# A change to a kernel

A Trainium2 kernel in raw Bass. Each change is traced through the code before it is run; then its result is given, and at the end why.

## The inputs

From the reference program:

~~~python
kernel_name = 'mk_conv_preact_d1_conv_nchw768_r2_e411df'
_drawn_inputs = setup_inputs
def setup_inputs(seed: int=0):
    np.random.seed(seed)
    _w = jnp.asarray
    def _rec_inputs():
        import jax
        import jax.numpy as jnp
        _gk = jax.random.key(seed)
        x = -0.0002221 + 1 * jax.random.normal(jax.random.fold_in(_gk, 1), (32, 384, 32, 32), jnp.float32)
        return x
    x = _rec_inputs()
    def _L0_conv_setup():
        import jax, jax.numpy as jnp
        import numpy as np
        DIM = 384
        HEADS = 12
        B, C, H, W = (32, DIM, 32, 32)
        key = jax.random.key(seed)
        k1, k2, k3, k4 = jax.random.split(key, 4)
        x = jax.random.normal(k1, (B, C, H, W), dtype=jnp.float32)
        scale = 1.0 / np.sqrt(DIM)
        qkv_w = jax.random.normal(k2, (DIM, DIM), dtype=jnp.float32) * scale
        temp = jnp.ones((HEADS, 1), dtype=jnp.float32)
        out_w = jax.random.normal(k3, (DIM, DIM), dtype=jnp.float32) * scale
        out_b = jax.random.normal(k4, (DIM,), dtype=jnp.float32) * 0.01
        return {'x': x, 'qkv_w': qkv_w, 'temp': temp, 'out_w': out_w, 'out_b': out_b}
    _L0_conv_all = _L0_conv_setup()
    _L0_conv_in = {k: v for k, v in _L0_conv_all.items() if k in ('qkv_w', 'temp', 'out_w', 'out_b')}
    del _L0_conv_all
    return {'x': x, 'L0_conv_qkv_w': _L0_conv_in['qkv_w'], 'L0_conv_temp': _L0_conv_in['temp'], 'L0_conv_out_w': _L0_conv_in['out_w'], 'L0_conv_out_b': _L0_conv_in['out_b']}
def setup_inputs(seed=0):
    import zlib
    import numpy as np
    out = dict(_drawn_inputs(seed))
    spreads = {'L0_conv_temp': (1.0, 0.6)}
    factors = {'L0_conv_out_b': 6.263}
    for name, (base, spread) in spreads.items():
        noise = np.random.default_rng([zlib.crc32(name.encode()), seed]).standard_normal(out[name].shape)
        drawn = base * np.exp(spread * noise) if base else spread * noise
        out[name] = jnp.asarray(drawn.astype(out[name].dtype))
    for name, factor in factors.items():
        out[name] = (out[name] * factor).astype(out[name].dtype)
    return out
~~~

## The kernel

This version passes the check below. Parts that the changes do not touch are left out, as marked.

~~~python
from contextlib import ExitStack
import concourse.bass as bass
from concourse import mybir
ALU = mybir.AluOpType
ACT = mybir.ActivationFunctionType
F32 = mybir.dt.float32
F32R = mybir.dt.float32r
AX_X = mybir.AxisListType.X
P = 128
GROUPS = 32
GN_EPS = 1e-5
NORM_FLOOR = 1e-12
SUM_FLOOR = 1e-8
SLOTS = 4
BANK = 512
QUAD = 32
(GN_MEASURED, GN_AGGREGATED, GN_LOGGED, GN_SEEDED, GN_SCALED, GN_RESIDUE, GN_ROOTED, GN_STEPS) = range(1, 9)
MM_AGGREGATED, MM_MEANS, MM_OFFSET, MM_SPREAD, MM_VARIANCES = range(1, 6)
BY_MATMUL = 3
HEADSUM_STEPS = 3
IDLE_TURNS = (6, 4, 8, 15)
SM_SHIFTED, SM_STEPS = 3, 8
ATTENDED = 3 + 4
U_STEPS = ATTENDED + 3
TILE_STEPS = 5
class Image:
    def __init__(self, number, slot):
        self.number, self.slot = number, slot % SLOTS
    def __add__(self, n):
        return Image(self.number + n, self.slot + n)
    def __sub__(self, n):
        return self + -n
    def follows(self, n):
        return not isinstance(self.number, int) or self.number >= n
    def counts(self, each, more=0):
        return self.number * each + more
    def of(self, dram):
        known = isinstance(self.number, int)
        return dram[self.number] if known else dram[bass.ds(self.number, 1)].squeeze(0)
FIRST = Image(0, 0)
def conv_attention(nc, x, qkv_w, temp, out_w, out_b, y):
    B, C, H, W = x.shape
    N = H * W
    HEADS = temp.shape[0]
    D = C // HEADS
    T = C // P
    HPT = P // D
    HALVES = N // BANK
    BLOCKS = N // P
    QUADS = P // QUAD
    PER_GROUP = C // GROUPS // T
# ... lines 52 to 54 left out
    with ExitStack() as ctx:
        def sb(name, shape, dt=F32):
            return ctx.enter_context(nc.sbuf_tensor(name, shape, dt))
        def pb(name, shape):
            return ctx.enter_context(nc.psum_tensor(name, shape, F32))
        def sem(name):
            return ctx.enter_context(nc.semaphore(name))
        X = sb("X", [P, SLOTS, T * N])
        XN = sb("XN", [P, T, N])
        XH = sb("XH", [P, T, N], F32R)
        XL = sb("XL", [P, T, N], F32R)
        WV = sb("WV", [P, 2, T, N])
        WS = sb("WS", [P, 2, T, N])
        UH = sb("UH", [P, T, N], F32R)
        UL = sb("UL", [P, T, N], F32R)
# ... lines 70 to 73 left out
        identity = sb("identity", [P, P])
        head_mask = sb("head_mask", [P, T, QUAD])
        ones = sb("ones", [P, P])
# ... lines 77 to 79 left out
        bias = sb("bias", [P, T])
# ... lines 81 to 93 left out
        residue = sb("residue", [P, 1])
        norm = sb("norm", [P, 2, 2])
        sumsq = sb("sumsq", [P, T])
        inv = sb("inv", [P, 2, T])
        headsum = sb("headsum", [P, T, QUAD])
        smax = sb("smax", [P, BLOCKS])
        SE = sb("SE", [P, BLOCKS, HEADS])
        ssum = sb("ssum", [P, BLOCKS])
        srec = sb("srec", [P, BLOCKS])
        PIT = sb("PIT", [P, T, QUAD + 1])
        PIB = sb("PIB", [P, T, BLOCKS * QUADS, QUAD + 1])
        pick = sb("pick", [P, T, HEADS])
        pi_tot = sb("pi_tot", [P, T])
        dots = sb("dots", [P, 4, T])
        stats_dram = nc.dram_tensor("stats_rows", [P, T * HALVES * 6], F32).ap()
        pi_dram = nc.dram_tensor("pi", [HEADS, BLOCKS * QUADS * (QUAD + 1)], F32).ap()
        acc = pb("acc", [P, T, N])
        scores = pb("scores", [P, BANK])
        ST = scores[:, N // QUADS:2 * N // QUADS].rearrange("p (b h) -> p b h", h=QUAD)
        EX = scores[:, 0:BLOCKS * HEADS].rearrange("p (b h) -> p b h", h=HEADS)
        PI = scores[:, P:P + HEADS * BLOCKS].rearrange("p (h b) -> p h b", h=HEADS)
        small = pb("small", [P, BANK])
        temp_ps = scores[:, C:C + HEADS]
        first_loaded = [sem(f"first_loaded_{t}") for t in range(T)]
        x_loaded = sem("x_loaded")
        y_stored = sem("y_stored")
        w1_loaded = sem("w1_loaded")
        w2_loaded = sem("w2_loaded")
        consts_loaded = sem("consts_loaded")
        masks_step = sem("masks_step")
        w2_mixed = sem("w2_mixed")
# ... lines 125 to 141 left out
        xl_done = sem("xl_done")
        m1_done = sem("m1_done")
        squared = sem("squared")
        w_kept = sem("w_kept")
        headsum_step = sem("headsum_step")
        scores_done = sem("scores_done")
        sm_step = sem("sm_step")
        exp_done = sem("exp_done")
        pi_written = [sem(f"pi_written_{t}") for t in range(T)]
        pi_spread = [sem(f"pi_spread_{t}") for t in range(T)]
        u_step = sem("u_step")
        tile_step = sem("tile_step")
        uh_done = sem("uh_done")
        ul_done = [sem(f"ul_done_{t}") for t in range(T)]
        m2_done = sem("m2_done")
        y_done = sem("y_done")
        def turned(k):
            if k in (T, T + 1):
                return (scores, small)[k - T][:, 0:C]
            bank = k if k < T else T * HALVES - 1
            return acc[:, bank // HALVES, (bank % HALVES) * BANK:(bank % HALVES) * BANK + C]
        raw_w1 = WV[:, 0].rearrange("p t n -> p (t n)")[:, 0:T * C].rearrange("p (t c) -> p t c", t=T)
        raw_w2 = WS[:, 0].rearrange("p t n -> p (t n)")[:, 0:T * C]
        minus_w2 = WV[:, 1].rearrange("p t n -> p (t n)")[:, 0:T * C].rearrange("p (t c) -> p t c", t=T)
        mixed_w2 = WS[:, 1].rearrange("p t n -> p (t n)")[:, 0:T * C]
        def has(j):
            return not isinstance(j.number, int) or 0 <= j.number < B
        def by_tiles(j):
            return not j.follows(1) or has(j) and not has(j + 1)
        def tile_steps(j, t, steps):
            return (T * TILE_STEPS if j.follows(1) else 0) + TILE_STEPS * t + steps
        def scale_of(t):
            return dots[:, 3, t:t + 1]
        def wait_weighed(eng, j, t):
            if by_tiles(j):
                eng.wait_ge(tile_step, tile_steps(j, t, TILE_STEPS))
            else:
                eng.wait_ge(u_step, j.counts(U_STEPS, ATTENDED + t + 1))
        def in_blocks(tile):
            return tile.rearrange("p (b n) -> p b n", n=QUAD)
        def norm_of(j):
            return norm[:, j.slot % 2, 0:1], norm[:, j.slot % 2, 1:2]
        def w_tile(j, t):
            return WV[:, j.slot % 2, t, :]
        def square_tile(j, t):
            return WS[:, j.slot % 2, t, :]
        def x_tile(j, t):
            return X[:, j.slot, t * N:(t + 1) * N]
        def write_stats(eng, j):
            if has(j):
                eng.wait_ge(gn_step, j.counts(GN_STEPS, GN_MEASURED))
                if j.follows(BY_MATMUL + 1):
                    eng.wait_ge(stats_gathered, j.counts(16, -16 * BY_MATMUL))
                eng.dma_start(stats_dram, stats[:].rearrange("p k s -> p (k s)")).then_inc(stats_written, 16)
        def gather_stats(eng, j):
            if has(j):
                eng.wait_ge(gn_step, j.counts(GN_STEPS, GN_AGGREGATED - GN_STEPS))
                eng.wait_ge(stats_written, j.counts(16, 16 - 16 * BY_MATMUL))
                rows = stats_dram.rearrange("(g k) s -> g (k s)", k=PER_GROUP).unsqueeze(1)
                eng.dma_start(gathered[:], rows.to_broadcast([GROUPS, PER_GROUP, PER_GROUP * T * HALVES * 6]))\
                        .then_inc(stats_gathered, 16)
        def pipeline(eng, step, first, last):
            loop_first, loop_end = 2, B - 2
            assert (loop_end - loop_first) % SLOTS == 0
            for i in range(first, loop_first):
                step(Image(i, i))
            with eng.Fori(loop_first, loop_end - SLOTS + 1, SLOTS) as i:
                for k in range(SLOTS):
                    step(Image(i + k, loop_first + k))
            for i in range(loop_end, last + 1):
                step(Image(i, i))
        block = ctx.enter_context(nc.Block())
        @block.sync
        def _(sp):
            def load(j):
                if has(j):
                    if j.follows(2):
                        sp.wait_ge(x_loaded, j.counts(16, -16))
                    sp.dma_start(X[:, j.slot, :], j.of(x_img)).then_inc(x_loaded, 16)
            for t in range(T):
                sp.dma_start(x_tile(FIRST, t), FIRST.of(x_img)[:, t * N:(t + 1) * N]).then_inc(first_loaded[t], 16)
            sp.dma_start(raw_w1, qkv_w.rearrange("(t p) c -> p t c", t=T)).then_inc(w1_loaded, 16)
            sp.dma_start(raw_w2, out_w.rearrange("(p t) o -> p (t o)", t=T)).then_inc(w2_loaded, 16)
            for j in range(1, SLOTS):
                load(Image(j, j))
            def store(j):
                if has(j):
                    sp.wait_ge(y_done, j.counts(T, T))
                    sp.dma_start(j.of(y_img), X[:, j.slot, :]).then_inc(y_stored, 16)
            def store_part(j, begin, end, finished):
                sp.wait_ge(y_done, j.counts(T, finished))
                columns = slice(begin, end)
                sp.dma_start(j.of(y_img)[:, columns], X[:, j.slot, columns]).then_inc(y_stored, 16)
            def spread_pi(j):
                if has(j):
                    sp.wait_ge(sm_step, j.counts(SM_STEPS, SM_STEPS))
                    for t in range(T):
                        rows = pi_dram[t * HPT:(t + 1) * HPT].rearrange("h (b q n) -> q (h b) n", b=BLOCKS, q=QUADS)
                        sp.dma_start(rows, PIT[:, t, :]).then_inc(pi_written[t], 16)
                    for t in range(T):
                        sp.wait_ge(pi_written[t], j.counts(16, 16))
                        heads = pi_dram[t * HPT:(t + 1) * HPT].unsqueeze(0)\
                            .to_broadcast([D, HPT, BLOCKS * QUADS * (QUAD + 1)])
                        sp.dma_start(PIB[:, t].rearrange("p b n -> p (b n)"), heads).then_inc(pi_spread[t], 16)
            def step(i):
                if not i.follows(2):
                    spread_pi(i)
                    return
                store(i - 2)
                if has(i - 2) and has(i + 2):
                    sp.wait_ge(y_stored, (i - 2).counts(16, 16))
                    load(i + 2)
                spread_pi(i)
            step(FIRST)
            step(FIRST + 1)
            write_stats(sp, FIRST + BY_MATMUL)
            gather_stats(sp, FIRST + BY_MATMUL)
            pipeline(sp, step, 2, B)
            last = Image(B - 1, B - 1)
            for t in range(T - 1):
                store_part(last, t * N, (t + 1) * N, t + 1)
            for h in range(HALVES):
                store_part(last, (T - 1) * N + h * BANK, (T - 1) * N + (h + 1) * BANK, T + h)
            sp.wait_ge(y_stored, (B - 1 + T - 1 + HALVES) * 16)
        @block.gpsimd
        def _(pool):
            pool.memset(identity[:], 0.0).then_inc(masks_step, 1)
            pool.memset(head_mask[:], 0.0).then_inc(masks_step, 1)
            pool.wait_ge(masks_step, 2)
            pool.affine_select(out=identity[:], in_=identity[:], compare_op=ALU.not_equal, fill=1.0, base=0,
                               pattern=[[-1, P]], channel_multiplier=1).then_inc(masks_step, 1)
            pool.wait_ge(w2_loaded, 16)
            pool.tensor_copy(mixed_w2.rearrange("p (m d h) -> p m d h", d=D, h=HPT),
                             raw_w2.rearrange("p (m h d) -> p m d h", d=D, h=HPT)).then_inc(w2_mixed, 1)
            def x_lo(j, t):
                if has(j) and j.follows(1):
                    pool.wait_ge(xn_done, j.counts(T, t + 1))
                    pool.wait_ge(xh_done, j.counts(T, t + 1))
                    pool.wait_ge(m1_done, j.counts(T))
                    pool.tensor_tensor(XL[:, t, :], XN[:, t, :], XH[:, t, :].bitcast(F32),
                                       ALU.subtract).then_inc(xl_done, 1)
            def step(i):
                for t in range(T):
                    x_lo(i + 1, t)
            pool.wait_ge(xn_done, T)
            pool.wait_ge(xh_done, T)
            pool.wait_ge(xl_done, T - 1)
            pool.tensor_tensor(XL[:, T - 1, :], XN[:, T - 1, :], XH[:, T - 1, :].bitcast(F32),
                               ALU.subtract).then_inc(xl_done, 1)
            for k in range(T):
                pool.wait_ge(w2_copied, k + 1)
                pool.tensor_tensor(W2L[:, k, :], minus_w2[:, k, :], W2H[:, k, :].bitcast(F32),
                                   ALU.subtract).then_inc(w2_lo, 1)
            step(FIRST)
            pool.wait_ge(tile_step, tile_steps(FIRST, T - 1, TILE_STEPS))
            x_lo(FIRST + 2, 0)
            pool.wait_ge(ul_done[T - 1], 1)
            x_lo(FIRST + 2, 1)
            x_lo(FIRST + 2, 2)
            pipeline(pool, step, 2, B)
        @block.scalar
        def _(act):
            act.dma_start(temp_row[:], temp.rearrange("h a -> a h")).then_inc(consts_loaded, 16)
            act.dma_start(bias[:], out_b.rearrange("(p t) -> p t", t=T)).then_inc(consts_loaded, 16)
            def group_seeds(j):
                if has(j):
                    act.wait_ge(gn_step, j.counts(GN_STEPS, GN_AGGREGATED))
                    act.activation(log_var[:], group_mv[:, 1:2], ACT.Ln, bias=gn_eps[:]).then_inc(gn_step, 1)
                    act.wait_ge(gn_step, j.counts(GN_STEPS, GN_LOGGED))
                    act.activation(seed[:], log_var[:], ACT.Exp, scale=-0.5).then_inc(gn_step, 1)
# ... lines 312 to 314 left out
            def w1_higher():
                for k in range(T):
                    act.wait_ge(weights_turned, k + 1)
                    act.activation(W1H[:, k, :], turned(k), ACT.Copy).then_inc(weights_hi, 1)
            def w2_higher():
                for k in range(T):
                    act.wait_ge(weights_turned, T + k + 1)
                    act.activation(W2H[:, k, :], turned(T + k), ACT.Copy, scale=-1.0).then_inc(weights_hi, 1)
                    act.activation(minus_w2[:, k, :], turned(T + k), ACT.Copy, scale=-1.0).then_inc(w2_copied, 1)
            def u_hi(j, t):
                if has(j):
                    wait_weighed(act, j, t)
                    if j.follows(1):
                        act.wait_ge(m2_done, j.counts(T))
                        act.wait_ge(ul_done[t], j.counts(1))
                    act.activation(UH[:, t, :], w_tile(j, t), ACT.Copy).then_inc(uh_done, 1)
            def square_w(i, t):
                if has(i):
                    act.wait_ge(m1_done, i.counts(T, t + 1))
                    if i.follows(2):
                        act.wait_ge(u_step, i.counts(U_STEPS, t + 1 - 2 * U_STEPS))
                        act.wait_ge(scores_done, i.counts(1, -1))
                    if i.follows(1):
                        act.wait_ge(headsum_step, i.counts(HEADSUM_STEPS))
                    act.activation(square_tile(i, t), acc[:, t, :], ACT.Square,
                                   accum_out=sumsq[:, t:t + 1]).then_inc(squared, 1)
            def keep_w(i, t):
                if has(i):
                    act.wait_ge(m1_done, i.counts(T, t + 1))
                    if not i.follows(2) and i.follows(1):
                        act.wait_ge(w2_lo, T)
                    if i.follows(2):
                        act.wait_ge(uh_done, i.counts(T, t + 1 - 2 * T))
                        act.wait_ge(ul_done[t], i.counts(1, -1))
                    act.activation(w_tile(i, t), acc[:, t, :], ACT.Copy).then_inc(w_kept, 1)
            def normalise(j, t):
                if has(j):
                    rstd_j, shift_j = norm_of(j)
                    act.wait_ge(gn_step, j.counts(GN_STEPS, GN_STEPS))
                    act.wait_ge(xl_done, j.counts(T, t + 1 - T))
                    act.activation(XN[:, t, :], x_tile(j, t), ACT.Identity, bias=shift_j,
                                   scale=rstd_j).then_inc(xn_done, 1)
            def x_hi(j, t):
                if has(j):
                    rstd_j, shift_j = norm_of(j)
                    act.wait_ge(gn_step, j.counts(GN_STEPS, GN_STEPS))
                    if j.follows(1):
                        act.wait_ge(m1_done, j.counts(T))
                        act.wait_ge(xl_done, j.counts(T, t + 1 - T))
                    act.activation(XH[:, t, :], x_tile(j, t), ACT.Identity, bias=shift_j,
                                   scale=rstd_j).then_inc(xh_done, 1)
            def exponentials(i):
                if has(i):
                    act.wait_ge(sm_step, i.counts(SM_STEPS, SM_SHIFTED))
                    act.activation(EX, SE[:], ACT.Exp).then_inc(exp_done, 1)
            def step(i):
                square_w(i, 0)
                keep_w(i, 0)
                u_hi(i - 1, 0)
                square_w(i, 1)
                u_hi(i - 1, 1)
                u_hi(i - 1, 2)
                square_w(i, 2)
                if has(i):
                    group_seeds(i + 1)
                keep_w(i, 1)
                keep_w(i, 2)
                normalise(i + 1, 0)
                x_hi(i + 1, 0)
                exponentials(i)
                normalise(i + 1, 1)
                x_hi(i + 1, 1)
                normalise(i + 1, 2)
                x_hi(i + 1, 2)
                write_stats(act, i + 2)
                gather_stats(act, i + 2)
            def first_steps():
                zero, one, two = FIRST, FIRST + 1, FIRST + 2
                square_w(zero, 0)
                keep_w(zero, 0)
                group_seeds(one)
                square_w(zero, 1)
                square_w(zero, 2)
                keep_w(zero, 1)
                normalise(one, 0)
                keep_w(zero, 2)
                exponentials(zero)
                normalise(one, 1)
                normalise(one, 2)
                square_w(one, 0)
                group_seeds(two)
                keep_w(one, 0)
                square_w(one, 1)
                square_w(one, 2)
                keep_w(one, 1)
                normalise(two, 0)
                u_hi(zero, 0)
                keep_w(one, 2)
                x_hi(two, 0)
                u_hi(zero, 1)
                u_hi(zero, 2)
                exponentials(one)
                for t in range(1, T):
                    normalise(two, t)
                    x_hi(two, t)
            w1_higher()
            for t in range(T):
                x_hi(FIRST, t)
            w2_higher()
            first_steps()
            pipeline(act, step, 2, B)
        @block.tensor
        def _(pe):
            def turn_weights(ks):
                columns1 = raw_w1.rearrange("p o (c k) -> p k o c", k=T)
                columns2 = mixed_w2.rearrange("p (m o c) -> p o m c", m=T, o=T)
                for k in ks:
                    for m in range(T):
                        raw = columns1[:, k, m, :] if k < T else columns2[:, k - T, m, :]
                        if k < T:
                            into = turned(k)[:, m * P:(m + 1) * P].rearrange("p (d h) -> p h d", h=HPT)
                        else:
                            into = turned(k)[:, m * P:(m + 1) * P]
                        last = pe.transpose(into, raw, identity[:])
                    last.then_inc(weights_turned, 1)
            def idle_turns(into, count):
                for _ in range(count):
                    pe.matmul(into, ones[:], ones[:], start=True, stop=True)
            def group_means(j):
                pe.wait_ge(groups_set, 2)
                pe.wait_ge(mm_gn, j.counts(MM_VARIANCES, MM_AGGREGATED))
                pe.matmul(small[:, 0:1], group_mean[:], part_mv[:, 0:1], start=True, stop=True).then_inc(mm_gn, 1)
            def group_variances(j):
                pe.wait_ge(mm_gn, j.counts(MM_VARIANCES, MM_SPREAD))
                pe.matmul(small[:, 1:2], group_mean[:], spread[:], start=True, stop=True).then_inc(mm_gn, 1)
            def term(out, m, left, right, n, k):
                w, r = left[n == 1], right[n == 2]
# ... lines 452 to 464 left out
            def acc_left(j, t):
                pe.wait_ge(y_done, j.counts(T, t + 1))
            def first_product(i, t):
                def before(n, k):
                    if t == 0 and n == 0:
                        pe.wait_ge(xh_done, i.counts(T, k + 1))
                    if t == 0 and n == 2:
                        pe.wait_ge(xl_done, i.counts(T, k + 1))
                if has(i):
                    acc_left(i - 2, t)
                    product(acc[:, t, :], t, (W1H, W1L), (XH, XL), before, {}).then_inc(m1_done, 1)
            def second_product(j, t, inside):
                def before(n, k):
                    if t == 0 and n == 0:
                        pe.wait_ge(uh_done, j.counts(T, k + 1))
                    if t == 0 and n == 2:
                        pe.wait_ge(ul_done[k], j.counts(1, 1))
                pe.wait_ge(squared, (j + 1).counts(T, t + 1))
                pe.wait_ge(w_kept, (j + 1).counts(T, t + 1))
                product(acc[:, t, :], t, (W2H, W2L), (UH, UL), before, inside).then_inc(m2_done, 1)
            def opening_product(i, order, between):
                for t, ns in order:
                    if ns == (0, 1) and i.follows(1):
                        pe.wait_ge(squared, i.counts(T, t + 1 - T))
                        pe.wait_ge(w_kept, i.counts(T, t + 1 - T))
                    for k in range(T):
                        for n in ns:
                            if t == 0 and n == 0:
                                pe.wait_ge(xh_done, i.counts(T, k + 1))
                            if t == 0 and n == 2:
                                pe.wait_ge(xl_done, i.counts(T, k + 1))
                            last = term(acc[:, t, :], t, (W1H, W1L), (XH, XL), n, k)
                        if t == T - 1 and ns == (0, 1):
                            last.then_inc(xh_read, 1)
                        elif ns == (2,) and k == T - 1:
                            last.then_inc(m1_done, 1)
                        for other in between.get((t, ns, k), ()):
                            other()
            def product_by_k(j):
                for k in range(T):
                    pe.wait_ge(uh_done, j.counts(T, k + 1))
                    for t in range(T):
                        if k == 0 and j.follows(1):
                            acc_left(j - 1, t)
                        elif k == 0:
                            pe.wait_ge(squared, (j + 1).counts(T, t + 1))
                            pe.wait_ge(w_kept, (j + 1).counts(T, t + 1))
                        for n in (0, 1):
                            term(acc[:, t, :], t, (W2H, W2L), (UH, UL), n, k)
                for t in range(T):
                    for k in range(T):
                        if t == 0:
                            pe.wait_ge(ul_done[k], j.counts(1, 1))
                        last = term(acc[:, t, :], t, (W2H, W2L), (UH, UL), 2, k)
                    last.then_inc(m2_done, 1)
            def head_sums(i):
                if not has(i):
                    return
                pe.wait_ge(headsum_step, i.counts(HEADSUM_STEPS, HEADSUM_STEPS))
                pe.wait_ge(squared, i.counts(T, T))
                if i.follows(1):
                    pe.wait_ge(sm_step, i.counts(SM_STEPS))
                for t in range(T):
                    for q in range(QUADS):
                        block_q = square_tile(i, t).rearrange("p (b q r) -> p q b r", q=QUADS, r=QUAD)[:, q]
                        last = pe.matmul(scores[q * QUAD:(q + 1) * QUAD, 0:N // QUADS], headsum[:, t, :],
                                         block_q, start=(t == 0), stop=(t == T - 1))
                last.then_inc(scores_done, 1)
            def step(i):
                if not has(i):
                    idle_turns(small[:, P:2 * P], IDLE_TURNS[3])
                    product_by_k(i - 1)
                    return
                first_product(i, 0)
                first_product(i, 1)
                first_product(i, 2)
                second_product(i - 1, 0, {(2, 0): lambda: head_sums(i)})
                second_product(i - 1, 1, {})
                second_product(i - 1, 2, {})
            pe.wait_ge(consts_loaded, 32)
            pe.wait_ge(ones_set, 1)
            pe.matmul(temp_ps, ones[0:1, :], temp_row[0:1, :], start=True, stop=True).then_inc(temp_spread, 1)
            idle_turns(acc[:, T - 1, 0:P], IDLE_TURNS[0])
            group_means(FIRST)
            pe.wait_ge(masks_step, 3)
            pe.wait_ge(w1_loaded, 16)
            turn_weights([0])
# ... lines 552 to 554 left out
            def turn_w2():
                pe.wait_ge(w2_mixed, 1)
                pe.wait_ge(temp_kept, 1)
                pe.wait_ge(gn_step, GN_AGGREGATED)
                turn_weights(range(T, 2 * T))
            hi, lo = (0, 1), (2,)
            pe.wait_ge(weights_lo, T)
            opening_product(FIRST, [(0, hi), (1, hi), (0, lo), (2, hi), (1, lo), (2, lo)],
                            {(0, hi, 2): [turn_w2],
                             (0, lo, 2): [lambda: pe.wait_ge(w2_copied, T)],
                             (2, hi, 0): [lambda: group_means(FIRST + 1)],
                             (2, hi, 2): [lambda: group_variances(FIRST + 1)]})
# ... lines 567 to 577 left out
        def _(dve):
            def at_channels(out, per_head):
                return dve.tensor_tensor(out, head_mask[:, :, 0:HEADS],
                                         per_head.unsqueeze(1).to_broadcast([P, T, HEADS]), ALU.mult)
            dve.memset(ones[:], 1.0).then_inc(ones_set, 1)
            dve.memset(gn_eps[:], GN_EPS).then_inc(ones_set, 1)
            def weights_lower(ks):
                for k in ks:
                    dve.wait_ge(weights_hi, k + 1)
                    dve.scalar_tensor_tensor(W1L[:, k, :], turned(k), 1.0, W1H[:, k, :].bitcast(F32), ALU.mult,
                                             ALU.subtract).then_inc(weights_lo, 1)
            def chain(semaphore, base):
                done = [0]
                def link(instruction, follows=True):
                    done[0] += 1
                    instruction.then_inc(semaphore, 1)
                    if follows:
                        dve.wait_ge(semaphore, base + done[0])
                return link
            def group_stats(j, tiles):
                if not has(j):
                    return
                if j.follows(1):
                    dve.wait_ge(x_loaded, j.counts(16))
                if j.follows(BY_MATMUL + 1) and tiles[0] == 0:
                    dve.wait_ge(stats_written, j.counts(16, -16 * BY_MATMUL))
                for t in tiles:
                    if not j.follows(1):
                        dve.wait_ge(first_loaded[t], 16)
                    for h in range(HALVES):
                        last = dve.bn_stats(stats[:, t * HALVES + h, :], x_tile(j, t)[:, h * BANK:(h + 1) * BANK])
                    if t == T - 1:
                        last.then_inc(gn_step, 1)
            def part_moments(j):
                dve.wait_ge(gn_step, j.counts(GN_STEPS, GN_MEASURED))
                dve.bn_aggr(part_mv[:], stats[:].rearrange("p k s -> p (k s)")).then_inc(mm_gn, 1)
# ... lines 614 to 619 left out
            def moments_kept(j):
                dve.wait_ge(mm_gn, j.counts(MM_VARIANCES, MM_VARIANCES))
                dve.tensor_copy(group_mv[:], small[:, 0:2]).then_inc(gn_step, 1)
            def group_moments(j):
                if has(j):
                    dve.wait_ge(stats_gathered, j.counts(16, 16 - 16 * BY_MATMUL))
                    dve.memset(wait_cell[:], 0.0)
                    dve.bn_aggr(group_mv[:], gathered[:]).then_inc(gn_step, 1)
# ... lines 628 to 647 left out
            def x_hi(j, t):
                rstd_j, shift_j = norm_of(j)
                dve.wait_ge(gn_step, j.counts(GN_STEPS, GN_STEPS))
                dve.wait_ge(xh_read, j.counts(T, t + 1 - T))
                dve.wait_ge(xl_done, j.counts(T, t + 1 - T))
                dve.tensor_scalar(XH[:, t, :], x_tile(j, t), rstd_j, shift_j, ALU.mult, ALU.add).then_inc(xh_done, 1)
            def x_lo(j, t):
                dve.wait_ge(xn_done, j.counts(T, t + 1))
                dve.wait_ge(xh_done, j.counts(T, t + 1))
                dve.tensor_tensor(XL[:, t, :], XN[:, t, :], XH[:, t, :].bitcast(F32), ALU.subtract)\
                    .then_inc(xl_done, 1)
            def head_sum_weights(j):
                if not has(j):
                    return
                link = chain(headsum_step, j.counts(HEADSUM_STEPS))
                dve.wait_ge(squared, j.counts(T, T))
                link(dve.tensor_scalar(inv[:, 0, :], sumsq[:], NORM_FLOOR ** 2, None, ALU.max))
                link(dve.reciprocal(inv[:, 1, :], inv[:, 0, :]))
# ... lines 666 to 679 left out
                                       smax[:].unsqueeze(2).to_broadcast([P, BLOCKS, HEADS]), ALU.subtract),
                     follows=False)
            def softmax_divide(j):
                if not has(j):
                    return
                link = chain(sm_step, j.counts(SM_STEPS, SM_SHIFTED))
                dve.wait_ge(exp_done, j.counts(1, 1))
                link(dve.tensor_reduce(ssum[:], EX, AX_X, ALU.add))
                link(dve.reciprocal(srec[:], ssum[:]))
                link(dve.tensor_tensor(PI.rearrange("p h b -> p b h"), EX,
                                       srec[:].unsqueeze(2).to_broadcast([P, BLOCKS, HEADS]), ALU.mult))
                if j.follows(1):
                    for t in range(T):
                        dve.wait_ge(pi_written[t], j.counts(16))
                link(dve.transpose(PIT[:, :, 0:QUAD], scores[:, P:P + HEADS * BLOCKS]))
                link(dve.tensor_reduce(PIT[:, :, QUAD], PIT[:, :, 0:QUAD], AX_X, ALU.add), follows=False)
            def dot(j, t):
                if has(j):
                    dve.wait_ge(pi_spread[t], j.counts(16, 16))
                    dve.wait_ge(squared, j.counts(T, t + 1))
                    dve.wait_ge(scores_done, j.counts(1, 1))
                    dve.tensor_tensor_reduce(in_blocks(square_tile(j, t)), PIB[:, t, :, 0:QUAD],
                                             in_blocks(square_tile(j, t)), 1.0, 0.0,
                                             ALU.mult, ALU.add, dots[:, 0, t:t + 1]).then_inc(u_step, 1)
            def attention(j, k):
                total, dot_all, both, inverse = pi_tot[:], dots[:, 0], dots[:, 1], dots[:, 2]
                if not has(j):
                    return
                if k > 0:
                    dve.wait_ge(u_step, j.counts(U_STEPS, T + k))
                if k == 0:
                    done = dve.tensor_reduce(total, PIB[:, :, :, QUAD], AX_X, ALU.add)
# ... lines 712 to 715 left out
                else:
                    done = dve.scalar_tensor_tensor(dots[:, 3], total, SUM_FLOOR, inverse, ALU.add, ALU.mult)
                done.then_inc(u_step, 1)
            def weigh(j, t):
                if has(j):
                    dve.wait_ge(u_step, j.counts(U_STEPS, ATTENDED))
                    dve.wait_ge(w_kept, j.counts(T, t + 1))
                    dve.scalar_tensor_tensor(in_blocks(w_tile(j, t)), in_blocks(w_tile(j, t)), dots[:, 3, t:t + 1],
                                             PIB[:, t, :, 0:QUAD], ALU.mult, ALU.mult).then_inc(u_step, 1)
            def attend_tile(j, t):
                total, dot_t, both, inverse = pi_tot[:, t:t + 1], dots[:, 0, t:t + 1], dots[:, 1, t:t + 1], dots[:, 2, t:t + 1]
                base = tile_steps(j, t, 0)
                dot(j, t)
                dve.tensor_reduce(total, PIB[:, t, :, QUAD], AX_X, ALU.add).then_inc(tile_step, 1)
                dve.wait_ge(tile_step, base + 1)
                dve.wait_ge(u_step, j.counts(U_STEPS, t + 1))
                dve.scalar_tensor_tensor(both, total, SUM_FLOOR, dot_t, ALU.add, ALU.add).then_inc(tile_step, 1)
                dve.wait_ge(tile_step, base + 2)
                dve.reciprocal(inverse, both).then_inc(tile_step, 1)
                dve.wait_ge(tile_step, base + 3)
                dve.scalar_tensor_tensor(scale_of(t), total, SUM_FLOOR, inverse, ALU.add, ALU.mult).then_inc(tile_step, 1)
                dve.wait_ge(tile_step, base + 4)
                dve.wait_ge(w_kept, j.counts(T, t + 1))
                dve.scalar_tensor_tensor(in_blocks(w_tile(j, t)), in_blocks(w_tile(j, t)), scale_of(t),
                                         PIB[:, t, :, 0:QUAD], ALU.mult, ALU.mult).then_inc(tile_step, 1)
            def finish_half(j, t, h):
                columns = slice(h * BANK, (h + 1) * BANK)
                dve.wait_ge(m2_done, j.counts(T, t + 1))
                dve.scalar_tensor_tensor(x_tile(j, t)[:, columns], acc[:, t, columns], bias[:, t:t + 1],
                                         x_tile(j, t)[:, columns], ALU.add, ALU.add).then_inc(y_done, 1)
            def last_step(j):
                finish(j - 1, 2)
                for t in range(T):
                    attend_tile(j, t)
                for t in range(T):
                    u_lo(j, t)
                finish(j, 0)
                finish(j, 1)
                for h in range(HALVES):
                    finish_half(j, 2, h)
            def u_lo(j, t):
                if has(j):
                    dve.wait_ge(uh_done, j.counts(T, t + 1))
                    wait_weighed(dve, j, t)
                    if j.follows(1):
                        dve.wait_ge(m2_done, j.counts(T))
                    dve.tensor_tensor(UL[:, t, :], w_tile(j, t), UH[:, t, :].bitcast(F32),
                                      ALU.subtract).then_inc(ul_done[t], 1)
            def finish(j, t):
                if not has(j):
                    return
                dve.wait_ge(m2_done, j.counts(T, t + 1))
                dve.scalar_tensor_tensor(x_tile(j, t), acc[:, t, :], bias[:, t:t + 1], x_tile(j, t),
                                         ALU.add, ALU.add).then_inc(y_done, 1)
            def step(i):
                if not has(i):
                    last_step(i - 1)
                    return
                finish(i - 2, 2)
                for t in range(T):
                    dot(i - 1, t)
                for k in range(4):
                    attention(i - 1, k)
                weigh(i - 1, 0)
                weigh(i - 1, 1)
                weigh(i - 1, 2)
                u_lo(i - 1, 0)
                u_lo(i - 1, 1)
                group_moments(i + 1)
                head_sum_weights(i)
                group_norm(i + 1)
                u_lo(i - 1, 2)
                group_stats(i + 2, [0])
                softmax_shift(i)
                softmax_divide(i)
                group_stats(i + 2, range(1, T))
                finish(i - 1, 0)
                finish(i - 1, 1)
            dve.wait_ge(masks_step, 3)
            dve.tensor_reduce(spans[:], identity[:].rearrange("p (g k) -> p g k", k=PER_GROUP),
                              AX_X, ALU.add).then_inc(groups_set, 1)
            dve.wait_ge(groups_set, 1)
            dve.tensor_scalar(group_mean[:].rearrange("p (g k) -> p g k", k=PER_GROUP),
                              spans[:].unsqueeze(2).to_broadcast([P, P // PER_GROUP, PER_GROUP]),
                              1.0 / PER_GROUP, None, ALU.mult).then_inc(groups_set, 1)
            group_stats(FIRST, range(T))
            part_moments(FIRST)
            def head_columns(t):
                dve.tensor_reduce(head_mask[:, t, t * HPT:(t + 1) * HPT],
                                  identity[:].rearrange("p (d h) -> p h d", h=HPT), AX_X, ALU.add).then_inc(heads_set, 1)
            head_columns(0)
            part_spreads(FIRST)
# ... lines 808 to 813 left out
            dve.wait_ge(temp_kept, 1)
            dve.tensor_reduce(temp_o[:], pick[:], AX_X, ALU.add).then_inc(temp_kept, 1)
            group_norm(FIRST)
            weights_lower(range(T))
# ... lines 818 to 825 left out
            dve.tensor_tensor(head_temp[:], head_mask[:], temp_o[:].unsqueeze(2).to_broadcast([P, T, QUAD]),
                              ALU.mult).then_inc(temp_kept, 1)
            part_spreads(one)
            moments_kept(one)
# ... lines 830 to 856 left out
_INS = ["x", "L0_conv_qkv_w", "L0_conv_temp", "L0_conv_out_w", "L0_conv_out_b"]
def kernel(**inputs):
# ... lines 859 to 864 left out
    for name in _INS:
        a = _np.ascontiguousarray(inputs[name])
        arrays[f"in_{name}"] = a
        args.append(nc.dram_tensor(f"in_{name}", a.shape, _mybir.dt.from_np(a.dtype), kind="ExternalInput").ap())
    shape = arrays["in_x"].shape
    args.append(nc.dram_tensor("out_y", shape, _mybir.dt.float32, kind="ExternalOutput").ap())
# ... lines 871 to 874 left out
~~~

## The check

Each version is built for the chip and then run in the instruction-level simulator with its race detector on. The run must end, and the outputs must be finite and agree with the reference within bounds. A version can fail by a data race, a semaphore race, a deadlock, NaN or inf, wrong values, a read of memory that it has not written, or a refusal by the build. The simulator fills memory that was never written with NaN and refuses most reads of bytes that still belong to an earlier tile. The race detector takes semaphore waits and drains, with what follows from them, as order. Queue order serves between TensorE's matmuls and transposes, except in the row-tile case below; on another engine it does not order a compute instruction's write after an earlier compute instruction's read, whatever the distance. It also counts as data races, when nothing orders them, two engines on one PSUM bank and 32-partition quadrant, reads included; two matmuls from different row tiles of one tiling mode into one bank and quadrant; and two Pool instructions in which different Q7 cores both read or both write the same 16 partitions, the cores being counted from each operand's start partition. A wait on an engine's compute instruction covers its earlier compute instructions. Most reads of SBUF or PSUM bytes last written under another tensor's name are refused, padding included.

## Change 1, to the kernel above

~~~diff
--- before.py
+++ after.py
@@ -18,7 +18,7 @@
 MM_AGGREGATED, MM_MEANS, MM_OFFSET, MM_SPREAD, MM_VARIANCES = range(1, 6)
 BY_MATMUL = 3
 HEADSUM_STEPS = 3
-IDLE_TURNS = (6, 4, 8, 15)
+IDLE_TURNS = (6, 4, 8)
 SM_SHIFTED, SM_STEPS = 3, 8
 ATTENDED = 3 + 4
 U_STEPS = ATTENDED + 3
@@ -100,6 +100,8 @@
         SE = sb("SE", [P, BLOCKS, HEADS])
         ssum = sb("ssum", [P, BLOCKS])
         srec = sb("srec", [P, BLOCKS])
+        pi_part = sb("pi_part", [P, HPT])
+        pi_heads = sb("pi_heads", [P, BLOCKS, HPT])
         PIT = sb("PIT", [P, T, QUAD + 1])
         PIB = sb("PIB", [P, T, BLOCKS * QUADS, QUAD + 1])
         pick = sb("pick", [P, T, HEADS])
@@ -108,11 +110,12 @@
         stats_dram = nc.dram_tensor("stats_rows", [P, T * HALVES * 6], F32).ap()
         pi_dram = nc.dram_tensor("pi", [HEADS, BLOCKS * QUADS * (QUAD + 1)], F32).ap()
         acc = pb("acc", [P, T, N])
-        scores = pb("scores", [P, BANK])
+        spread_ps = pb("spread_ps", [P, 2, BANK])
+        scores = spread_ps[:, 1]
         ST = scores[:, N // QUADS:2 * N // QUADS].rearrange("p (b h) -> p b h", h=QUAD)
         EX = scores[:, 0:BLOCKS * HEADS].rearrange("p (b h) -> p b h", h=HEADS)
         PI = scores[:, P:P + HEADS * BLOCKS].rearrange("p (h b) -> p h b", h=HEADS)
-        small = pb("small", [P, BANK])
+        small = spread_ps[:, 0]
         temp_ps = scores[:, C:C + HEADS]
         first_loaded = [sem(f"first_loaded_{t}") for t in range(T)]
         x_loaded = sem("x_loaded")
@@ -151,6 +154,11 @@
         pi_spread = [sem(f"pi_spread_{t}") for t in range(T)]
         u_step = sem("u_step")
         tile_step = sem("tile_step")
+        tile_held = sem("tile_held")
+        heads_kept = sem("heads_kept")
+        heads_widened = sem("heads_widened")
+        rows_spread = sem("rows_spread")
+        totals_spread = sem("totals_spread")
         uh_done = sem("uh_done")
         ul_done = [sem(f"ul_done_{t}") for t in range(T)]
         m2_done = sem("m2_done")
@@ -168,6 +176,12 @@
             return not isinstance(j.number, int) or 0 <= j.number < B
         def by_tiles(j):
             return not j.follows(1) or has(j) and not has(j + 1)
+        def by_pe(j):
+            return j.follows(1) and by_tiles(j)
+        def pe_spread(j):
+            return 1
+        def rows_moved(j, t, more=0):
+            return j.counts(16, more - (16 if t == 0 and False else 0))
         def tile_steps(j, t, steps):
             return (T * TILE_STEPS if j.follows(1) else 0) + TILE_STEPS * t + steps
         def scale_of(t):
@@ -185,6 +199,10 @@
             return WV[:, j.slot % 2, t, :]
         def square_tile(j, t):
             return WS[:, j.slot % 2, t, :]
+        def wide_part(j):
+            return square_tile(j + 1, 1)[:, 0:P]
+        def wide_heads(j):
+            return square_tile(j + 1, 0)
         def x_tile(j, t):
             return X[:, j.slot, t * N:(t + 1) * N]
         def write_stats(eng, j):
@@ -235,11 +253,12 @@
             def spread_pi(j):
                 if has(j):
                     sp.wait_ge(sm_step, j.counts(SM_STEPS, SM_STEPS))
-                    for t in range(T):
+                    tiles = range(1 if by_pe(j) else 0, T)
+                    for t in tiles:
                         rows = pi_dram[t * HPT:(t + 1) * HPT].rearrange("h (b q n) -> q (h b) n", b=BLOCKS, q=QUADS)
                         sp.dma_start(rows, PIT[:, t, :]).then_inc(pi_written[t], 16)
-                    for t in range(T):
-                        sp.wait_ge(pi_written[t], j.counts(16, 16))
+                    for t in tiles:
+                        sp.wait_ge(pi_written[t], rows_moved(j, t, 16))
                         heads = pi_dram[t * HPT:(t + 1) * HPT].unsqueeze(0)\
                             .to_broadcast([D, HPT, BLOCKS * QUADS * (QUAD + 1)])
                         sp.dma_start(PIB[:, t].rearrange("p b n -> p (b n)"), heads).then_inc(pi_spread[t], 16)
@@ -367,6 +386,13 @@
                 if has(i):
                     act.wait_ge(sm_step, i.counts(SM_STEPS, SM_SHIFTED))
                     act.activation(EX, SE[:], ACT.Exp).then_inc(exp_done, 1)
+            def widen_heads(j):
+                act.wait_ge(heads_kept, pe_spread(j))
+                if j.follows(1):
+                    act.wait_ge(u_step, (j - 1).counts(U_STEPS, 1))
+                act.activation(wide_heads(j).rearrange("p (b d h) -> p b d h", b=BLOCKS, d=D),
+                               pi_heads[:].unsqueeze(2).to_broadcast([P, BLOCKS, D, HPT]), ACT.Copy)\
+                    .then_inc(heads_widened, 1)
             def step(i):
                 square_w(i, 0)
                 keep_w(i, 0)
@@ -422,7 +448,20 @@
                 x_hi(FIRST, t)
             w2_higher()
             first_steps()
-            pipeline(act, step, 2, B)
+            pipeline(act, step, 2, B - 1)
+            last = Image(B - 1, B - 1)
+            widen_heads(last)
+            act.wait_ge(heads_kept, 2)
+            act.wait_ge(u_step, last.counts(U_STEPS, 2 - U_STEPS))
+            act.activation(wide_part(last).rearrange("p (d h) -> p d h", d=D),
+                           pi_part[:].unsqueeze(1).to_broadcast([P, D, HPT]), ACT.Copy).then_inc(heads_widened, 1)
+            u_hi(last, 0)
+            act.wait_ge(m2_done, last.counts(T))
+            act.wait_ge(xl_done, last.counts(T, T))
+            act.wait_ge(m1_done, last.counts(T, T))
+            act.activation(XN[:, 0, :], acc[:, T - 1, :], ACT.Identity, bias=bias[:, T - 1:T]).then_inc(tile_held, 1)
+            u_hi(last, 1)
+            u_hi(last, 2)
         @block.tensor
         def _(pe):
             def turn_weights(ks):
@@ -504,7 +543,9 @@
                 for k in range(T):
                     pe.wait_ge(uh_done, j.counts(T, k + 1))
                     for t in range(T):
-                        if k == 0 and j.follows(1):
+                        if k == 0 and j.follows(1) and t == T - 1:
+                            pe.wait_ge(tile_held, 1)
+                        elif k == 0 and j.follows(1):
                             acc_left(j - 1, t)
                         elif k == 0:
                             pe.wait_ge(squared, (j + 1).counts(T, t + 1))
@@ -530,16 +571,27 @@
                         last = pe.matmul(scores[q * QUAD:(q + 1) * QUAD, 0:N // QUADS], headsum[:, t, :],
                                          block_q, start=(t == 0), stop=(t == T - 1))
                 last.then_inc(scores_done, 1)
+            def spread_totals(j):
+                pe.wait_ge(heads_widened, 2)
+                pe.wait_ge(y_done, (j - 1).counts(T, 1))
+                pe.matmul(acc[:, 0, 0:1], wide_part(j), ones[:, 0:1], start=True, stop=True).then_inc(totals_spread, 1)
+            def spread_heads(j):
+                pe.wait_ge(heads_widened, pe_spread(j))
+                pe.wait_ge(sm_step, j.counts(SM_STEPS, SM_STEPS))
+                for b in range(BLOCKS):
+                    last = pe.transpose(spread_ps[:].rearrange("p k n -> p (k n)")[:, b * P:(b + 1) * P],
+                                        wide_heads(j)[:, b * P:(b + 1) * P], identity[:])
+                last.then_inc(rows_spread, 1)
             def step(i):
                 if not has(i):
-                    idle_turns(small[:, P:2 * P], IDLE_TURNS[3])
                     product_by_k(i - 1)
                     return
+                late = not has(i + 1)
                 first_product(i, 0)
                 first_product(i, 1)
                 first_product(i, 2)
                 second_product(i - 1, 0, {(2, 0): lambda: head_sums(i)})
-                second_product(i - 1, 1, {})
+                second_product(i - 1, 1, {(1, 2): lambda: spread_heads(i), (2, 1): lambda: spread_totals(i)} if late else {})
                 second_product(i - 1, 2, {})
             pe.wait_ge(consts_loaded, 32)
             pe.wait_ge(ones_set, 1)
@@ -686,16 +738,22 @@
                 dve.wait_ge(exp_done, j.counts(1, 1))
                 link(dve.tensor_reduce(ssum[:], EX, AX_X, ALU.add))
                 link(dve.reciprocal(srec[:], ssum[:]))
+                if by_pe(j):
+                    dve.tensor_tensor(pi_heads[:], EX[:, :, 0:HPT],
+                                      srec[:].unsqueeze(2).to_broadcast([P, BLOCKS, HPT]), ALU.mult).then_inc(heads_kept, 1)
+                    dve.wait_ge(heads_kept, 1)
+                    dve.tensor_reduce(pi_part[:], pi_heads[:].rearrange("p b h -> p h b"), AX_X, ALU.add).then_inc(heads_kept, 1)
                 link(dve.tensor_tensor(PI.rearrange("p h b -> p b h"), EX,
                                        srec[:].unsqueeze(2).to_broadcast([P, BLOCKS, HEADS]), ALU.mult))
                 if j.follows(1):
                     for t in range(T):
-                        dve.wait_ge(pi_written[t], j.counts(16))
+                        if j.follows(2) or rows_moved(j, t) > 0:
+                            dve.wait_ge(pi_written[t], rows_moved(j, t))
                 link(dve.transpose(PIT[:, :, 0:QUAD], scores[:, P:P + HEADS * BLOCKS]))
                 link(dve.tensor_reduce(PIT[:, :, QUAD], PIT[:, :, 0:QUAD], AX_X, ALU.add), follows=False)
             def dot(j, t):
                 if has(j):
-                    dve.wait_ge(pi_spread[t], j.counts(16, 16))
+                    dve.wait_ge(pi_spread[t], rows_moved(j, t, 16))
                     dve.wait_ge(squared, j.counts(T, t + 1))
                     dve.wait_ge(scores_done, j.counts(1, 1))
                     dve.tensor_tensor_reduce(in_blocks(square_tile(j, t)), PIB[:, t, :, 0:QUAD],
@@ -722,11 +780,24 @@
                     dve.wait_ge(w_kept, j.counts(T, t + 1))
                     dve.scalar_tensor_tensor(in_blocks(w_tile(j, t)), in_blocks(w_tile(j, t)), dots[:, 3, t:t + 1],
                                              PIB[:, t, :, 0:QUAD], ALU.mult, ALU.mult).then_inc(u_step, 1)
-            def attend_tile(j, t):
+            def attend_tile(j, t, within=()):
                 total, dot_t, both, inverse = pi_tot[:, t:t + 1], dots[:, 0, t:t + 1], dots[:, 1, t:t + 1], dots[:, 2, t:t + 1]
                 base = tile_steps(j, t, 0)
-                dot(j, t)
-                dve.tensor_reduce(total, PIB[:, t, :, QUAD], AX_X, ALU.add).then_inc(tile_step, 1)
+                if t == 0 and by_pe(j):
+                    rows = spread_ps[:].rearrange("p k (b n) -> p (k b) n", n=QUAD)
+                    dve.wait_ge(rows_spread, pe_spread(j))
+                    dve.wait_ge(squared, j.counts(T, t + 1))
+                    dve.tensor_tensor_reduce(in_blocks(square_tile(j, t)), rows, in_blocks(square_tile(j, t)), 1.0, 0.0,
+                                             ALU.mult, ALU.add, dot_t).then_inc(u_step, 1)
+                    total = acc[:, 0, 0:1]
+                    dve.wait_ge(totals_spread, 1)
+                    dve.memset(wait_cell[:], 0.0).then_inc(tile_step, 1)
+                else:
+                    rows = PIB[:, t, :, 0:QUAD]
+                    dot(j, t)
+                    dve.tensor_reduce(total, PIB[:, t, :, QUAD], AX_X, ALU.add).then_inc(tile_step, 1)
+                for other in within:
+                    other()
                 dve.wait_ge(tile_step, base + 1)
                 dve.wait_ge(u_step, j.counts(U_STEPS, t + 1))
                 dve.scalar_tensor_tensor(both, total, SUM_FLOOR, dot_t, ALU.add, ALU.add).then_inc(tile_step, 1)
@@ -736,19 +807,22 @@
                 dve.scalar_tensor_tensor(scale_of(t), total, SUM_FLOOR, inverse, ALU.add, ALU.mult).then_inc(tile_step, 1)
                 dve.wait_ge(tile_step, base + 4)
                 dve.wait_ge(w_kept, j.counts(T, t + 1))
-                dve.scalar_tensor_tensor(in_blocks(w_tile(j, t)), in_blocks(w_tile(j, t)), scale_of(t),
-                                         PIB[:, t, :, 0:QUAD], ALU.mult, ALU.mult).then_inc(tile_step, 1)
+                dve.scalar_tensor_tensor(in_blocks(w_tile(j, t)), in_blocks(w_tile(j, t)), scale_of(t), rows,
+                                         ALU.mult, ALU.mult).then_inc(tile_step, 1)
+            def finish_held(j):
+                dve.wait_ge(tile_held, 1)
+                dve.tensor_tensor(x_tile(j, T - 1), XN[:, 0, :], x_tile(j, T - 1), ALU.add).then_inc(y_done, 1)
             def finish_half(j, t, h):
                 columns = slice(h * BANK, (h + 1) * BANK)
                 dve.wait_ge(m2_done, j.counts(T, t + 1))
                 dve.scalar_tensor_tensor(x_tile(j, t)[:, columns], acc[:, t, columns], bias[:, t:t + 1],
                                          x_tile(j, t)[:, columns], ALU.add, ALU.add).then_inc(y_done, 1)
             def last_step(j):
-                finish(j - 1, 2)
-                for t in range(T):
+                for t in range(1, T):
                     attend_tile(j, t)
                 for t in range(T):
                     u_lo(j, t)
+                finish_held(j - 1)
                 finish(j, 0)
                 finish(j, 1)
                 for h in range(HALVES):
@@ -790,6 +864,8 @@
                 softmax_divide(i)
                 group_stats(i + 2, range(1, T))
                 finish(i - 1, 0)
+                if not has(i + 1):
+                    attend_tile(i, 0)
                 finish(i - 1, 1)
             dve.wait_ge(masks_step, 3)
             dve.tensor_reduce(spans[:], identity[:].rearrange("p (g k) -> p g k", k=PER_GROUP),
~~~

### Trace

1. Hunks in order.
   - `IDLE_TURNS` loses its fourth entry.
   - `pi_part` [128,4] and `pi_heads` [128,8,4] are added in SBUF.
   - `scores` and `small` become banks 1 and 0 of `spread_ps`.
   - Five semaphores are added, and the helpers `by_pe`, `pe_spread`, `rows_moved`, `wide_part`, `wide_heads`.
   - SP skips tile 0 of the last image in `spread_pi`.
   - ACT gains `widen_heads`, ends its pipeline at B-1, and gains a tail that writes `XN[:, 0]`.
   - PE waits on `tile_held` for tile 2, gains `spread_heads` and `spread_totals`, and drops the idle turns.
   - DVE writes `pi_heads` and `pi_part`, runs `attend_tile(31, 0)` in step 31, and uses `finish_held`.

2. Allocation. `acc` is 3 × 1024 fp32, or 6 banks, and `spread_ps` is 2 banks, so the total is 8 as before. SBUF grows by 16 + 128 bytes of data per partition, which is small. `turned(T)` and `turned(T+1)` slice `scores` and `small` as before, each inside one bank. Nothing else named `IDLE_TURNS[3]` among the printed lines.

3. Which image is special? `by_pe(j)` needs `follows(1)` and `by_tiles`. Image 0 gives False, a loop image gives `has(j+1)` True and so False, 31 gives True, and 32 fails `has`. So only 31 changes. `rows_moved(j,t,m)` reduces to `16j+m`. At 31 DVE waits for `pi_written[0]` ≥ 496, which images 0..30 deliver. `pi_spread[1]` and `pi_spread[2]` reach 512. Nobody waits for `pi_spread[0]` at 512, because tile 0 no longer calls `dot`.

4. ACT pipeline. Iterations after the loop are now 30 and 31. The old step 32 did only `u_hi(31, 0..2)`; all its other calls fail `has`. The tail issues those three.

5. Wide buffers. Image 31 has slot 3, so `j+1` has slot 0: `wide_heads` is `WS[:,0,0,:]` and `wide_part` is `WS[:,0,1,0:128]`, formerly image 30's squares. Can ACT overwrite them under a reader? `widen_heads` waits for `u_step` ≥ 301, which is `dot(30,0)`; the second copy waits for 310-8 = 302, which is `dot(30,1)`. Each dot waited for `scores_done` ≥ 31, so `head_sums(30)` has read too. That closes it.

6. `pi_heads` on DVE. It reads `EX[:, :, 0:4]` (PSUM) and `srec` (SBUF), the latter waited for by `link`. `heads_kept` becomes 1 and is waited for, then `pi_part` reduces over b and makes 2. ACT waits for 1 and for 2 before its respective reads. The output view [P,8,32,4] and the broadcast input agree in shape, with three free dimensions.

7. `spread_heads`. PE waits for `heads_widened` ≥ 1 and `sm_step` ≥ 31·8+8 = 256. The shift makes 3 steps and the divide 5, so 256 is the last reduce, after every DVE read of `scores`. ACT's `EX` write precedes it through `exp_done`. Eight fp32 transposes write columns 128b..128b+127; b = 0..3 stay in the first bank and 4..7 in the second. All 1024 columns are written. `small` is last used in the start-up, which the main chain has passed.

8. Is the layout right? Column `d*4+h` of block b holds `pi_heads[p,b,h]`, so the transpose gives partition `(d h)`, column `b*128+p`, with `p = q*32+r`. The old `PIB[:,0]` has partition `(d h)` from the [D, HPT] broadcast and block `b*4+q`, element r. `rows` as `"p k (b n) -> p (k b) n"` gives 32 groups of 32 in the same order. Tile 0 uses heads 0..3. The values match.

9. `spread_totals`. `wide_part` as stationary times a column of ones sums over 128 partitions, with `pi_part` already summed over b: the total per channel. It writes `acc[:,0,0:1]`, bank 0, after `y_done` ≥ 91, which is `finish(30,0)`. ACT's reads of that tile for image 31 ended before `second_product(30,0)`, by its `squared` and `w_kept` waits. Could PE later overwrite or collide on bank 0 while DVE reads `total`? The next writer is `product_by_k(31)`, which first waits for `uh_done` ≥ 94; `u_hi(31,0)` waits for `tile_step` ≥ 20, the weighing of tile 0, after the last read of `total`. Closed.

10. `attend_tile(31,0)`. Base is 15; the memset makes 16, three scalar steps make 19, the weigh 20. `u_step` goes to 311, and `attention(30)` plus the weighs gave 310. Each DVE instruction has at most one PSUM tensor input, within the PSUM rule of the Trainium skill. `square_tile(31,0)` is rewritten after `rows_spread`, a PE increment later than `head_sums(31)`. The writes to `dots[:,3,0]` come after `u_lo(30,t)` waited for the weighs that read it. Banks 6 and 7 have no later PE writer, the idle turns being gone.

11. `XN[:,0]` reuse. ACT waits for `m2_done` ≥ 93 (product 30 tile 2), `xl_done` ≥ 96 (Pool's last XN reads) and `m1_done` ≥ 96. It reads banks 4 and 5; PE enters them only after `tile_held` ≥ 1, and meanwhile writes banks 0 to 3. DVE adds `XN[:,0]` to `x_tile(30,2)` after `tile_held`; bias was added by ACT. `y_done` becomes 93 there, followed by 94..97, so the SP counts hold.

12. Cycle check at the end. DVE passes `finish(30,0)` (m2 91, issued before the hooks), then waits for rows and totals. PE's hooks in `second_product(30,1)` need ACT's two widenings and `y_done` 91, all earlier. ACT's widenings need only `heads_kept` and `dot(30,*)`. PE's next `acc_left(30,1)` needs 92, from DVE after tile 0. ACT issues `u_hi(31,0)` before the held copy and needs no DVE work beyond tile 0 for it. No cycle appears. `product` is partly left out; keys `(1,2)` and `(2,1)` have the form of the existing `(2,0)` hook. If a hook were not called, DVE would hang, but the printed use gives (n, k) over n 0..2 and k 0..2.

13. Weighing. The riskiest access is the total put into `acc` bank 0 between two products; `y_done` ≥ 91 before it and `uh_done` ≥ 94 after it close both sides. The new layouts agree and each new semaphore has one incrementing engine. The forecast is that the version passes, the residual risk lying in unseen `product`.

Verdict before the run: it passes the check (chance of passing: 88 in 100).

### Result

The version passed the check.

## Why change 1 passed

A near version failed with a data race:

~~~text
PsumBankConflict: PSUM bank conflict (core 0): DVE READ(spread_ps) and the earlier Activation READ(spread_ps) both use PSUM bank 6, partitions 0-31, and nothing orders them: the earlier instruction is Activation instruction #636 and engine DVE is only synchronized with Activation instructions through #635.
Prior Instruction I-1193 : ACT Activation wait:S[u_step]>=302 out=[dt.float32@WS_set+1024:[[6144, 128], [1, 1024]], dt.float32@pi_tot_set:[[3, 128], [1, 1]]] in=[dt.float32@spread_ps_set:[[1024, 128], [1, 1024]], 0, 1, 0] func=ActivationFunctionType.Copy  update:S[totals_kept]++1
[cut]
~~~

From that version to this one (the hunks that bear on the fault; 3 others are left out):

~~~diff
--- before.py
+++ after.py
@@ -391,10 +394,4 @@
                                pi_heads[:].unsqueeze(2).to_broadcast([P, BLOCKS, D, HPT]), ACT.Copy)\
                     .then_inc(heads_widened, 1)
-            def totals(j):
-                act.wait_ge(rows_spread, pe_spread(j))
-                if j.follows(1):
-                    act.wait_ge(u_step, (j - 1).counts(U_STEPS, 2))
-                act.activation(square_tile(j + 1, 1), spread_ps[:].rearrange("p k n -> p (k n)"), ACT.Copy,
-                               accum_out=pi_tot[:, 0:1]).then_inc(totals_kept, 1)
             def step(i):
                 square_w(i, 0)
@@ -455,5 +452,8 @@
             last = Image(B - 1, B - 1)
             widen_heads(last)
-            totals(last)
+            act.wait_ge(heads_kept, 2)
+            act.wait_ge(u_step, last.counts(U_STEPS, 2 - U_STEPS))
+            act.activation(wide_part(last).rearrange("p (d h) -> p d h", d=D),
+                           pi_part[:].unsqueeze(1).to_broadcast([P, D, HPT]), ACT.Copy).then_inc(heads_widened, 1)
             u_hi(last, 0)
             act.wait_ge(m2_done, last.counts(T))
@@ -572,4 +572,8 @@
                                          block_q, start=(t == 0), stop=(t == T - 1))
                 last.then_inc(scores_done, 1)
+            def spread_totals(j):
+                pe.wait_ge(heads_widened, 2)
+                pe.wait_ge(y_done, (j - 1).counts(T, 1))
+                pe.matmul(acc[:, 0, 0:1], wide_part(j), ones[:, 0:1], start=True, stop=True).then_inc(totals_spread, 1)
             def spread_heads(j):
                 pe.wait_ge(heads_widened, pe_spread(j))
@@ -588,5 +592,5 @@
                 first_product(i, 2)
                 second_product(i - 1, 0, {(2, 0): lambda: head_sums(i)})
-                second_product(i - 1, 1, {(1, 2): lambda: spread_heads(i)} if late else {})
+                second_product(i - 1, 1, {(1, 2): lambda: spread_heads(i), (2, 1): lambda: spread_totals(i)} if late else {})
                 second_product(i - 1, 2, {})
             pe.wait_ge(consts_loaded, 32)
@@ -738,4 +742,6 @@
                     dve.tensor_tensor(pi_heads[:], EX[:, :, 0:HPT],
                                       srec[:].unsqueeze(2).to_broadcast([P, BLOCKS, HPT]), ALU.mult).then_inc(heads_kept, 1)
+                    dve.wait_ge(heads_kept, 1)
+                    dve.tensor_reduce(pi_part[:], pi_heads[:].rearrange("p b h -> p h b"), AX_X, ALU.add).then_inc(heads_kept, 1)
                 link(dve.tensor_tensor(PI.rearrange("p h b -> p b h"), EX,
                                        srec[:].unsqueeze(2).to_broadcast([P, BLOCKS, HEADS]), ALU.mult))
@@ -784,5 +790,6 @@
                     dve.tensor_tensor_reduce(in_blocks(square_tile(j, t)), rows, in_blocks(square_tile(j, t)), 1.0, 0.0,
                                              ALU.mult, ALU.add, dot_t).then_inc(u_step, 1)
-                    dve.wait_ge(totals_kept, pe_spread(j))
+                    total = acc[:, 0, 0:1]
+                    dve.wait_ge(totals_spread, 1)
                     dve.memset(wait_cell[:], 0.0).then_inc(tile_step, 1)
                 else:
~~~

The easiest break was tile 0's total for the last image. In the near version `totals` had ACT read all of `spread_ps` after `rows_spread`, while DVE's `tensor_tensor_reduce` on `rows` waited for that same `rows_spread`. The wait on `totals_kept` stood only after that DVE read. The message names this pair's ACT side, I-1193 (update `totals_kept`), against a DVE read of bank 6, with DVE synchronized only through ACT #635. The PSUM skill page states the rule: two different engines on one bank and quadrant collide, reads included.

In the passing version ACT never reads `spread_ps` after the transposes. DVE reduces `pi_heads` to `pi_part`, ACT copies that SBUF tile into `wide_part`, and PE forms the sum in `acc[:, 0, 0:1]`, bank 0. DVE's read of it follows `dve.wait_ge(totals_spread, 1)`. Before that matmul, `pe.wait_ge(y_done, (j - 1).counts(T, 1))`, 91, puts `finish(30, 0)` behind it. The next PE write to bank 0 waits for `uh_done` 94, hence for `tile_step` 20, tile 0's weighing. ACT's held copy reads banks 4 and 5, not 6 or 7.

On a chip. No chip run of this version is shown, and a pass in the simulator leaves that open.

The trace in hindsight. The forecast was right. Step 9 decided it: the counts 91, 94 and 20 recount correctly and enclose the total in bank 0. Step 10 clears banks 6 and 7 of later PE writers only; it does not ask whether ACT also reads them while DVE does, which is exactly where the near version failed. Steps 6 and 11 hold the needed facts, ACT reading SBUF and banks 4 and 5, without joining them. Step 12 rested on the partly left-out `product` for the hooks at `(1, 2)` and `(2, 1)`; the completed run settles that both were called.

To carry over. When one PE result in PSUM is given to two engines behind the same semaphore, check that their reads of each bank and quadrant are ordered with each other. Waiting for the producer orders neither reader against the other.
